# A change to a kernel

A Trainium2 kernel in raw Bass. Each change is traced through the code before it is run; then its result is given, and at the end why.

## The inputs

The reference program's inputs, by name, type and shape:

~~~text
x: float32 [4096, 512]
adj: int32 [4096, 4096]
L0_gnn_W: float32 [8, 512, 64]
L0_gnn_a1: float32 [8, 64]
L0_gnn_a2: float32 [8, 64]
L1_gnn_W: float32 [512, 512]
L1_gnn_a: float32 [1, 8, 128]
L2_gnn_W: float32 [512, 512]
L2_gnn_a_l: float32 [4, 128]
L2_gnn_a_r: float32 [4, 128]
L3_gnn_w_self: float32 [512, 512]
L3_gnn_w_neigh: float32 [512, 512]
~~~

## The kernel

This version passes the check below. Parts that the changes do not touch are left out, as marked.

~~~python
import concourse.bass as bass
from concourse import mybir
from contextlib import ExitStack
# ... lines 4 to 10 stand in the diff
AX = mybir.AxisListType
N = 4096
F = 512
P = 128
NC = N // P
KC = F // P
# ... lines 17 to 27 stand in the diff
    nc.all_engine_barrier()
def free_semaphores(nc, sems):
    nc.clear_and_free_semaphores(sems)
    nc.all_engine_barrier()
class Layer:
# ... lines 33 to 45 stand in the diff
        def sem(name):
            sems.append(nc.alloc_semaphore(name))
            return sems[-1]
# ... lines 49 to 58 stand in the diff
                for b in range(2):
                    sp.wait_ge(converted[b], ONE + t)
                    sp.dma_start(raw[b][:, :], adj[bass.ds((2 * t + b) * P, P), :]).then_inc(loaded[b], 16)
        @block.vector
        def _(dve):
            with dve.Fori(0, NC // 2) as t:
                for b in range(2):
                    dve.wait_ge(loaded[b], ONE + 16 * t + 16)
                    dve.wait_ge(bank_turned[b], ONE + 4 * t)
                    nc.vector.tensor_scalar(one[b][:, :], raw[b][:, :], 0.0, None, ALU.is_gt)\
# ... lines 69 to 96 stand in the diff
class Norm:
    def __init__(self, nc, sb, sem, G):
        self.nc, self.G = nc, G
# ... lines 100 to 110 left out
        self.ready = sem("x_ready")
    def rows(self, dve, g, x, b):
        nc, G, step, base = self.nc, self.G, self.step, ONE + self.STEPS * g
# ... lines 114 to 139 left out
    def rsqrt(self, act, g):
# ... lines 141 to 143 left out
        self.nc.scalar.activation(self.rs0[:, :], self.lnv[:, :], ACT.Exp, scale=-0.5).then_inc(self.rs0_ready, 1)
def add_elu(nc, dve, g, xg, og, neg, sems):
    dve.wait_ge(sems["added"], ONE + 2 * g)
    nc.vector.tensor_scalar(neg[:, :, :], og, 0.0, None, ALU.min).then_inc(sems["neg"], 1)
    nc.vector.scalar_tensor_tensor(xg, og, 0.0, xg, ALU.max, ALU.add).then_inc(sems["added"], 1)
    dve.wait_ge(sems["exp"], ONE + g + 1)
    dve.wait_ge(sems["added"], ONE + 2 * g + 1)
# ... lines 151 to 157 stand in the diff
    LOADS = 16 * (2 if ln else 1)
    ctx = ExitStack()
    with ctx:
        def sb(name, shape, dt):
            return ctx.enter_context(nc.sbuf_tensor(f"{name}_{number}", shape, dt))
        def ps(name, shape, dt):
            return ctx.enter_context(nc.psum_tensor(f"{name}_{number}", shape, dt))
        sems = []
        def sem(name):
            sems.append(nc.alloc_semaphore(f"{name}_{number}"))
            return sems[-1]
        w_sb = sb("w_sb", [P, KC, F], F32)
        wa_tmp = sb("wa_tmp", [P, KC, F], F32)
        a_bc = sb("a_bc", [P, 2, F], F32)
        wa = sb("wa", [P, KC, 2 * H], F32)
        x = sb("x", [P, 2, G, F], F32)
        if ln:
            o = sb("o", [P, 2, G, F], F32)
            neg = wa_tmp
            norm = Norm(nc, sb, sem, G)
            eluw = {k: sem(f"elu_{k}") for k in ("neg", "exp", "added")}
# ... lines 179 to 185 stand in the diff
        rho = sb("rho", [P, G, 2, H], F32)
        vf = [sb(f"vf{b}", [P, H, 2, D + 1], F32) for b in range(2)]
# ... lines 188 to 196 stand in the diff
        x_stored = [sem(f"x_stored{b}") for b in range(2)]
        turned = [sem(f"turned{b}") for b in range(2)]
        xT_ready = sem("xT_ready")
        f_done, f_copied = sem("f_done"), sem("f_copied")
        fT_done, fT_copied, fT_stored = sem("fT_done"), sem("fT_copied"), sem("fT_stored")
        wx_done, rho_step, v_ready = sem("wx_done"), sem("rho_step"), sem("v_ready")
        high_ready, low_ready = sem("high_ready"), sem("low_ready")
        v_stored = [sem(f"v_stored{b}") for b in range(2)]
        rf_step, rf_ready = sem("rf_step"), sem("rf_ready")
        start_at_one(nc, sems)
        block = ctx.enter_context(nc.Block())
# ... lines 208 to 210 left out
        f1_v = f1_dram[0:H, :].rearrange("h (g c p) -> g h c p", c=G, p=P)
        v_v = v_dram[:, 0:H * lay.VW].rearrange("(c p) m -> c p m", p=P)
# ... lines 213 to 230 left out
        def _(dve):
# ... lines 232 to 250 left out
            def values(g):
# ... lines 252 to 260 left out
                for c in range(G):
# ... lines 262 to 268 left out
                    nc.vector.tensor_copy(vf[b][:, :, :, D:D + 1],
# ... lines 270 to 278 stand in the diff
                    layernorm(2 * r + 1, r, 1)
# ... lines 280 to 285 left out
            else:
                with dve.Fori(0, NG) as g:
                    values(g)
# ... lines 289 to 294 stand in the diff
                if elu:
# ... lines 296 to 298 left out
            def turn(g, r, b):
                act.wait_ge(wx_done, ONE + G * g)
                for c in range(G):
                    act.wait_ge(turned[b], ONE + G * r + c + 1)
                    nc.scalar.activation(xT[:, c, :, :], pT[c % 2][:, :, :], ACT.Copy).then_inc(xT_ready, 1)
                act.wait_ge(f_done, ONE + g + 1)
                act.wait_ge(fT_done, ONE + g)
                nc.scalar.activation(fst[:, :, :], pF, ACT.Copy).then_inc(f_copied, 1)
                nc.scalar.activation(f12[:, bass.ds(G * g, G), 0:2 * H], pF, ACT.Copy).then_inc(f_copied, 1)
# ... lines 308 to 318 stand in the diff
                    act.dma_start(v_v[G * g + c], vh[c % 2][:, :, :, :, :].rearrange("p h k s d -> p (h k s d)"))\
                        .then_inc(v_stored[c % 2], 16)
                for c in range(G):
                    b = c % 2
                    act.wait_ge(v_stored[b], ONE + 16 * (2 * g + c // 2))
                    act.wait_ge(v_ready, ONE + 3 * (G * g + c) + 3)
                    nc.scalar.activation(vh[b][:, :, :, 0, :], vf[b][:, :, :, :], ACT.Copy).then_inc(high_ready, 1)
# ... lines 326 to 331 stand in the diff
            def rows(g, r, b):
# ... lines 333 to 335 left out
            rows(0, 0, 0)
# ... lines 337 to 350 left out
                    act.wait_ge(x_stored[b], ONE + 16 * (NG // 2))
# ... lines 352 to 358 stand in the diff
            with pool.Fori(0, NC // 2) as t:
                for b in range(2):
                    pool.wait_ge(high_ready, ONE + 2 * t + b + 1)
                    nc.gpsimd.tensor_tensor(vh[b][:, :, :, 1, :], vf[b][:, :, :, :], vh[b][:, :, :, 0, :], ALU.subtract)\
                        .then_inc(low_ready, 1)
        @block.tensor
        def _(pe):
            def group(g, r, b):
                for c in range(G):
# ... lines 368 to 375 left out
                    for kc in range(KC):
                        last = nc.tensor.transpose(pT[c % 2][:, kc, :], x[:, b, c, kc * P:(kc + 1) * P], ident[:, :])
                    last.then_inc(turned[b], 1)
                pe.wait_ge(f_copied, ONE + 4 * g)
                for c in range(G):
                    pe.wait_ge(xT_ready, ONE + G * g + c + 1)
# ... lines 382 to 414 stand in the diff
            return ctx.enter_context(nc.sbuf_tensor(f"{name}_{number}", shape, dt))
        sems = []
# ... lines 417 to 581 stand in the diff
    ctx = ExitStack()
    with ctx:
        def sb(name, shape, dt):
            return ctx.enter_context(nc.sbuf_tensor(f"{name}_{number}", shape, dt))
        r_bc = sb("r_bc", [P, F], F32)
# ... lines 587 to 593 stand in the diff
    with ctx:
        def sb(name, shape, dt):
            return ctx.enter_context(nc.sbuf_tensor(f"{name}_3a", shape, dt))
        def ps(name, shape, dt):
            return ctx.enter_context(nc.psum_tensor(f"{name}_3a", shape, dt))
        sems = []
        def sem(name):
            sems.append(nc.alloc_semaphore(f"{name}_3a"))
            return sems[-1]
# ... lines 603 to 609 left out
        xT = sb("xT", [P, 2, KC, P], F32)
# ... lines 611 to 614 left out
        pW = [ps(f"pW{b}", [P, F], F32) for b in range(2)]
# ... lines 616 to 620 left out
        turned = [sem(f"turned{b}") for b in range(2)]
# ... lines 622 to 624 left out
        block = ctx.enter_context(nc.Block())
# ... lines 626 to 630 left out
        def _(sp):
            for k, w in enumerate((w_self, w_neigh)):
                sp.dma_start(w_rows[:, k, :, :], w.rearrange("(c p) f -> p c f", p=P)).then_inc(w_loaded, 16)
            with sp.Fori(0, NG // 2) as r:
                for b in range(2):
                    sp.wait_ge(turned[b], ONE + G * r)
                    sp.wait_ge(x_stored[b], ONE + 16 * r)
                    sp.dma_start(x[:, b, :, :], x_v[2 * r + b]).then_inc(x_loaded[b], 16)
                    sp.dma_start(o[:, b, :, :], o_v[2 * r + b]).then_inc(x_loaded[b], 16)
# ... lines 640 to 691 left out
        def _(pe):
# ... lines 693 to 705 left out
            with pe.Fori(0, NG // 2) as r:
                for b in range(2):
                    g = 2 * r + b
                    for c in range(G):
# ... lines 710 to 716 left out
                        last.then_inc(turned[b], 1)
# ... lines 718 to 722 left out
                        for kc in range(KC):
                            last = nc.tensor.matmul(pW[c % 2][:, :], xT[:, c % 2, kc, :], wT[:, kc, :],
# ... lines 725 to 731 stand in the diff
            return ctx.enter_context(nc.sbuf_tensor(f"{name}_3b", shape, dt))
        sems = []
# ... lines 734 to 749 stand in the diff
            dve.wait_ge(split, ONE + 1)
            nc.vector.tensor_tensor(rest[:, 0, :], x0[:, :], parts[:, :, 0], ALU.subtract).then_inc(split, 1)
            dve.wait_ge(split, ONE + 2)
            nc.vector.tensor_copy(parts[:, :, 1], rest[:, 0, :]).then_inc(split, 1)
            dve.wait_ge(split, ONE + 3)
# ... lines 755 to 785 stand in the diff
    with ctx:
        def sb(name, shape, dt):
            return ctx.enter_context(nc.sbuf_tensor(f"{name}_3c", shape, dt))
        sems = []
        def sem(name):
            sems.append(nc.alloc_semaphore(f"{name}_3c"))
            return sems[-1]
# ... lines 793 to 796 left out
        stored = [sem(f"stored{b}") for b in range(2)]
        y_step, added = sem("y_step"), sem("added")
        start_at_one(nc, sems)
        block = ctx.enter_context(nc.Block())
        x_v = x_dram.rearrange("(g c p) f -> g p c f", c=G, p=P)
        y_v = y_dram.rearrange("(g c p) f -> g p c f", c=G, p=P)
        out_v = out.rearrange("(g c p) f -> g p c f", c=G, p=P)
        @block.sync
        def _(sp):
            with sp.Fori(0, NG // 2) as r:
                for b in range(2):
                    sp.wait_ge(stored[b], ONE + 16 * r)
                    sp.dma_start(x[:, b, :, :], x_v[2 * r + b]).then_inc(loaded[b], 16)
                    sp.dma_start(y[:, b, :, :], y_v[2 * r + b]).then_inc(loaded[b], 16)
        @block.scalar
        def _(act):
            with act.Fori(0, NG // 2) as r:
                for b in range(2):
                    g = 2 * r + b
                    norm.rsqrt(act, g)
                    act.wait_ge(norm.ready, ONE + G * g + G)
                    act.dma_start(out_v[g], x[:, b, :, :]).then_inc(stored[b], 16)
            for b in range(2):
                act.wait_ge(stored[b], ONE + 16 * (NG // 2))
        @block.vector
        def _(dve):
            with dve.Fori(0, NG // 2) as r:
                for b in range(2):
                    g = 2 * r + b
                    dve.wait_ge(loaded[b], ONE + 32 * r + 32)
                    for c in range(G):
                        nc.vector.scalar_tensor_tensor(y[:, b, c, :], r_bc[:, :], s_col[:, bass.ds(G * g + c, 1)],
                                                       y[:, b, c, :], ALU.mult, ALU.add).then_inc(y_step, 1)
# ... lines 830 to 833 left out
                    norm.rows(dve, g, x, b)
    free_semaphores(nc, sems)
def gat_kernel(nc, x, adj, W0, a1, a2, W1, a, W2, a_l, a_r, w_self, w_neigh, out):
    def dram(name, shape, dt):
        return nc.dram_tensor(name, shape, dt, kind="Internal").ap()
# ... lines 839 to 857 stand in the diff
            def _(pool):
                nc.gpsimd.memset(ident[:, :], 0.0).then_inc(made, 1)
                nc.gpsimd.memset(ident_bf[:, :], 0.0).then_inc(made, 1)
                pool.wait_ge(made, 2)
                for m in (ident, ident_bf):
                    nc.gpsimd.affine_select(out=m[:, :], in_=m[:, :], compare_op=ALU.not_equal, fill=1.0, base=0,
# ... lines 864 to 883 stand in the diff
    import numpy as np
# ... lines 885 to 897 left out
~~~

## The check

Each version is built for the chip and then run in the instruction-level simulator with its race detector on. The run must end, and the outputs must be finite and agree with the reference within bounds. A version can fail by a data race, a semaphore race, a deadlock, NaN or inf, wrong values, a read of memory that it has not written, or a refusal by the build. The simulator fills memory that was never written with NaN and refuses most reads of bytes that still belong to an earlier tile.

## Change 1, to the kernel above

~~~diff
--- before.py
+++ after.py
@@ -4,7 +4,6 @@
 F32 = mybir.dt.float32
 BF16 = mybir.dt.bfloat16
 F16 = mybir.dt.float16
-I8 = mybir.dt.int8
 I32 = mybir.dt.int32
 ALU = mybir.AluOpType
 ACT = mybir.ActivationFunctionType
@@ -17,11 +16,8 @@
 EPS = 1e-5
 SLOPE = 0.2
 VSCALE = 512.0
-IB = 1024
-NIB = N // IB
-CB = IB // P
-PASSES = 4
 ONE = 1
+TINY = 1e-30
 def start_at_one(nc, sems):
     for s in sems:
         nc.gpsimd.sem_inc(s, ONE)
@@ -33,13 +29,20 @@
     def __init__(self, heads):
         self.H = heads
         self.D = F // heads
-        self.HP = heads // PASSES
         self.VW = 2 * 2 * (self.D + 1)
-def load_adjacency(nc, adj, code, ident_bf):
+        self.CPB = 512 // (2 * (self.D + 1))
+        if self.CPB == 3:
+            self.CPB = 2
+        self.IB = 8 * self.CPB * P
+        self.NIB = N // self.IB
+        self.CB = self.IB // P
+def load_adjacency(nc, adj, mask, mask_dram, ident_bf):
     ctx = ExitStack()
     with ctx:
         raw = [ctx.enter_context(nc.sbuf_tensor(f"adj_raw{b}", [P, N], I32)) for b in range(2)]
         one = [ctx.enter_context(nc.sbuf_tensor(f"adj_one{b}", [P, N], BF16)) for b in range(2)]
+        G = 4
+        odd = [ctx.enter_context(nc.sbuf_tensor(f"adj_odd{b}", [P, NC // 2, G * P], BF16)) for b in range(2)]
         turned = [[ctx.enter_context(nc.psum_tensor(f"adj_turned{b}{g}", [P, 8, P], BF16)) for g in range(4)]
                   for b in range(2)]
         sems = []
@@ -49,10 +52,12 @@
         loaded = [sem(f"adj_loaded{b}") for b in range(2)]
         converted = [sem(f"adj_converted{b}") for b in range(2)]
         bank_turned = [sem(f"adj_bank_turned{b}") for b in range(2)]
-        coded_dve = [sem(f"adj_coded_dve{b}") for b in range(2)]
-        coded_act = [sem(f"adj_coded_act{b}") for b in range(2)]
+        kept = [sem(f"adj_kept{b}") for b in range(2)]
+        staged = [sem(f"adj_staged{b}") for b in range(2)]
+        stored = [sem(f"adj_stored{s}") for s in range(2)]
         start_at_one(nc, sems)
         block = ctx.enter_context(nc.Block())
+        dram_v = mask_dram.rearrange("c p (g i) -> g p c i", i=G * P)
         @block.sync
         def _(sp):
             with sp.Fori(0, NC // 2) as t:
@@ -69,28 +74,34 @@
                         .then_inc(converted[b], 1)
                     for g in range(2):
                         dve.wait_ge(bank_turned[b], ONE + 4 * t + g + 1)
-                        nc.vector.tensor_scalar(code[:, 8 * g:8 * g + 8, bass.ds((2 * t + b) * P, P)],
-                                                turned[b][g][:, :, :], 2.0, -1.0, ALU.mult, ALU.add)\
-                            .then_inc(coded_dve[b], 1)
+                        nc.vector.tensor_copy(mask[:, 8 * g:8 * g + 8, bass.ds((2 * t + b) * P, P)],
+                                              turned[b][g][:, :, :]).then_inc(kept[b], 1)
         @block.scalar
         def _(act):
-            with act.Fori(0, NC // 2) as t:
-                for b in range(2):
-                    for g in range(2, 4):
-                        act.wait_ge(bank_turned[b], ONE + 4 * t + g + 1)
-                        nc.scalar.activation(code[:, 8 * g:8 * g + 8, bass.ds((2 * t + b) * P, P)],
-                                             turned[b][g][:, :, :], ACT.Copy, bias=-1.0, scale=2.0)\
-                            .then_inc(coded_act[b], 1)
+            with act.Fori(0, NC // (2 * G)) as t:
+                for s in range(2):
+                    act.wait_ge(stored[s], ONE + 16 * t)
+                    for c in range(G):
+                        b = c % 2
+                        for g in range(2, 4):
+                            act.wait_ge(bank_turned[b], ONE + 4 * (4 * t + 2 * s + c // 2) + g + 1)
+                            nc.scalar.activation(odd[s][:, 8 * (g - 2):8 * (g - 2) + 8, c * P:(c + 1) * P],
+                                                 turned[b][g][:, :, :], ACT.Copy).then_inc(staged[b], 1)
+                    for b in range(2):
+                        act.wait_ge(staged[b], ONE + 2 * (4 * t + 2 * s + 2))
+                    act.dma_start(dram_v[2 * t + s], odd[s][:, :, :]).then_inc(stored[s], 16)
+            for s in range(2):
+                act.wait_ge(stored[s], ONE + 16 * (NC // (2 * G)))
         @block.tensor
         def _(pe):
             with pe.Fori(0, NC // 2) as t:
                 for b in range(2):
                     pe.wait_ge(converted[b], ONE + t + 1)
-                    pe.wait_ge(coded_dve[b], ONE + 2 * t)
-                    pe.wait_ge(coded_act[b], ONE + 2 * t)
+                    pe.wait_ge(kept[b], ONE + 2 * t)
+                    pe.wait_ge(staged[b], ONE + 2 * t)
                     for g in range(4):
                         for c in range(8):
-                            j = (8 * g + c) * P
+                            j = (2 * (8 * (g % 2) + c) + g // 2) * P
                             last = nc.tensor.transpose(turned[b][g][:, c, :], one[b][:, j:j + P], ident_bf[:, :])
                         last.then_inc(bank_turned[b], 1)
     free_semaphores(nc, sems)
@@ -151,7 +162,7 @@
     nc.vector.scalar_tensor_tensor(xg, neg[:, :, :], -1.0, xg, ALU.add, ALU.add).then_inc(sems["added"], 1)
 def prepare(nc, lay, number, x_in, attn, elu, w, a_src, a_dst, x_out, v_dram, f1_dram, cols, ident):
     H, D = lay.H, lay.D
-    f12, beta, rowf = cols
+    f12, beta, ndelta, rowf = cols
     G = 4
     NG = NC // G
     ln = attn is not None
@@ -179,7 +190,7 @@
             x_ready = norm.ready
         xT = sb("xT", [P, G, KC, P], F32)
         fst = sb("fst", [P, G, 2 * H], F32)
-        fT = sb("fT", [2 * H, G, P], F32)
+        fT = sb("fT", [2 * H, G, P], I32)
         ebd = sb("ebd", [P, G, 2, H], F32)
         ebr = sb("ebr", [P, G, 2, H], BF16)
         rec = sb("rec", [P, G, 2, H], F32)
@@ -188,9 +199,10 @@
         vh = [sb(f"vh{b}", [P, H, 2, 2, D + 1], F16) for b in range(2)]
         rfm = sb("rfm", [P, NC, H, 2], F32)
         pT = [ps(f"pT{b}", [P, KC, P], F32) for b in range(2)]
-        pW = [ps(f"pW{b}", [P, F], F32) for b in range(2)]
+        pW = [ps(f"pW{c}", [P, F], F32) for c in range(G)]
         pF = ps("pF", [P, G, P], F32)[:, :, 0:2 * H]
-        pFT = ps("pFT", [P, G, P], F32)[0:2 * H, :, :]
+        pFT_f = ps("pFT", [P, G, P], F32)[0:2 * H, :, :]
+        pFT = pFT_f.bitcast(I32)
         w_loaded, a_loaded = sem("w_loaded"), sem("a_loaded")
         wa_step, wa_ready = sem("wa_step"), sem("wa_ready")
         x_loaded = [sem(f"x_loaded{b}") for b in range(2)]
@@ -270,9 +282,12 @@
                                           rho[:, c, :, :].rearrange("p k (h o) -> p h k o", o=1)).then_inc(v_ready, 1)
                     dve.wait_ge(wx_done, ONE + G * g + c + 1)
                     for k in range(2):
-                        nc.vector.tensor_tensor(vf[b][:, :, k, 0:D], pW[b][:, :].rearrange("p (h o) -> p h o", h=H),
+                        nc.vector.tensor_tensor(vf[b][:, :, k, 0:D], pW[c][:, :].rearrange("p (h o) -> p h o", h=H),
                                                 rho[:, c, k, :].rearrange("p (h o) -> p h o", o=1).to_broadcast([P, H, D]), ALU.mult)\
                             .then_inc(v_ready, 1)
+                dve.wait_ge(fT_done, ONE + g + 1)
+                dve.wait_ge(fT_stored, ONE + 16 * g)
+                nc.vector.tensor_scalar(fT[:, :, :], pFT, -2, None, ALU.bitwise_and).then_inc(fT_copied, 1)
             if ln:
                 layernorm(0, 0, 0)
                 with dve.Fori(0, NG // 2 - 1) as r:
@@ -289,6 +304,11 @@
             f1 = f12[:, :, 0:H]
             for k, s in enumerate((1.0 - SLOPE, SLOPE - 1.0)):
                 nc.vector.tensor_scalar(rfm[:, :, :, k], f1, s, 0.0, ALU.mult, ALU.min).then_inc(rf_step, 1)
+            f2 = f12[:, :, H:2 * H]
+            nc.vector.tensor_scalar(f2, f2, TINY, None, ALU.add).then_inc(rf_step, 1)
+            nc.vector.tensor_scalar(ndelta[:, :, 0:H], beta[:, :, 1, 0:H], -1.0, None, ALU.mult).then_inc(rf_step, 1)
+            dve.wait_ge(rf_step, ONE + 4)
+            nc.vector.tensor_scalar(f2.bitcast(I32), f2.bitcast(I32), 1, None, ALU.bitwise_or).then_inc(rf_step, 1)
         @block.scalar
         def _(act):
             def rsqrt(g):
@@ -308,11 +328,6 @@
                 act.wait_ge(rho_step, ONE + 4 * g)
                 nc.scalar.activation(ebd[:, :, 0, :], pF[:, :, H:2 * H], ACT.Exp).then_inc(f_copied, 1)
                 nc.scalar.activation(ebd[:, :, 1, :], pF[:, :, H:2 * H], ACT.Exp, scale=SLOPE).then_inc(f_copied, 1)
-                act.wait_ge(fT_done, ONE + g + 1)
-                act.wait_ge(fT_stored, ONE + 16 * g)
-                nc.scalar.activation(fT[:, :, :], pFT, ACT.Copy).then_inc(fT_copied, 1)
-                act.wait_ge(fT_copied, ONE + g + 1)
-                act.dma_start(f1_v[g], fT[0:H, :, :]).then_inc(fT_stored, 16)
             def high(g):
                 def store(c):
                     act.wait_ge(low_ready, ONE + G * g + c + 1)
@@ -326,6 +341,8 @@
                     if c:
                         store(c - 1)
                 store(G - 1)
+                act.wait_ge(fT_copied, ONE + g + 1)
+                act.dma_start(f1_v[g], fT[0:H, :, :].bitcast(F32)).then_inc(fT_stored, 16)
             def store_rows(g, r, b):
                 act.wait_ge(x_ready, ONE + G * (g + 1))
                 act.dma_start(xo_v[g], x[:, b, :, :]).then_inc(x_stored[b], 16)
@@ -352,7 +369,7 @@
             act.wait_ge(fT_stored, ONE + 16 * NG)
             for b in range(2):
                 act.wait_ge(v_stored[b], ONE + 16 * (NC // 2))
-            act.wait_ge(rf_step, ONE + 2)
+            act.wait_ge(rf_step, ONE + 5)
             nc.scalar.activation(rowf[:, :, 0:2 * H], rfm[:, :, :, :].rearrange("p c h k -> p c (h k)"), ACT.Exp).then_inc(rf_ready, 1)
         @block.gpsimd
         def _(pool):
@@ -382,33 +399,31 @@
                     for kc in range(KC):
                         last = nc.tensor.matmul(pF[:, c, :], xT[:, c, kc, :], wa[:, kc, :], start=kc == 0, stop=kc == KC - 1)
                 last.then_inc(f_done, 1)
+                for c in range(G):
+                    if c == 0:
+                        pe.wait_ge(v_ready, ONE + 3 * G * g)
+                    for kc in range(KC):
+                        last = nc.tensor.matmul(pW[c][:, :], xT[:, c, kc, :], w_sb[:, kc, :],
+                                                start=kc == 0, stop=kc == KC - 1)
+                    last.then_inc(wx_done, 1)
                 pe.wait_ge(f_copied, ONE + 4 * g + 1)
                 pe.wait_ge(fT_copied, ONE + g)
                 for c in range(G):
-                    last = nc.tensor.transpose(pFT[:, c, :], fst[:, c, :], ident[:, :])
+                    last = nc.tensor.transpose(pFT_f[:, c, :], fst[:, c, :], ident[:, :])
                 last.then_inc(fT_done, 1)
-                for c in range(G):
-                    if c < 2:
-                        pe.wait_ge(v_ready, ONE + 3 * G * g)
-                    else:
-                        pe.wait_ge(v_ready, ONE + 3 * (G * g + c - 1))
-                    for kc in range(KC):
-                        last = nc.tensor.matmul(pW[c % 2][:, :], xT[:, c, kc, :], w_sb[:, kc, :],
-                                                start=kc == 0, stop=kc == KC - 1)
-                    last.then_inc(wx_done, 1)
             pe.wait_ge(wa_step, ONE + 4)
             with pe.Fori(0, NG // 2) as r:
                 for b in range(2):
                     group(2 * r + b, r, b)
     free_semaphores(nc, sems)
-def attend(nc, lay, number, code, v_dram, f1_dram, attn, cols, ident_bf):
-    H, D, HP, VW = lay.H, lay.D, lay.HP, lay.VW
-    f12, beta, rowf = cols
+def attend(nc, lay, number, mask, mask_dram, v_dram, f1_dram, attn, cols, ident_bf):
+    H, D, VW, IB, NIB, CB, CPB = lay.H, lay.D, lay.VW, lay.IB, lay.NIB, lay.CB, lay.CPB
+    f12, beta, ndelta, rowf = cols
     D1 = D + 1
-    PW = HP * VW
-    BLOCKS = PASSES * NIB
-    PAIRS = NC // 2
-    VL = 8
+    NB = CB // CPB
+    BLOCKS = H * NIB
+    U = 4
+    ROUNDS = NC // U
     ctx = ExitStack()
     with ctx:
         def sb(name, shape, dt):
@@ -417,165 +432,208 @@
         def sem(name):
             sems.append(nc.alloc_semaphore(f"{name}_{number}"))
             return sems[-1]
-        val = sb("val", [P, NC, PW], F16)
-        f1b = [sb(f"f1b{b}", [P, HP, IB], F32) for b in range(2)]
-        mask = [sb(f"mask{b}", [P, IB], BF16) for b in range(2)]
-        y = [sb(f"y{b}", [P, HP, IB], BF16) for b in range(2)]
-        S = [sb(f"S{b}", [P, HP, IB], BF16) for b in range(2)]
-        T = [sb(f"T{b}", [P, HP, IB], BF16) for b in range(2)]
-        part = sb("part", [P, 2, CB, HP, D1], F32)
-        rden = sb("rden", [P, CB, HP], F32)
-        res = part[:, 1, :, :, :].rearrange("p c h d -> p (c h d)")[:, 0:CB * HP * D]\
-            .rearrange("p (c h d) -> p c h d", c=CB, h=HP)
-        acc = ctx.enter_context(nc.psum_tensor(f"acc_{number}", [P, CB, 512], F32))
-        v_loaded = sem("val_loaded")
+        val = sb("val", [P, NC, VW], F16)
+        f1b = [sb(f"f1b{b}", [P, 1, IB], F32) for b in range(2)]
+        odd = [sb(f"odd{k}", [P, IB], BF16) for k in range(U // 2)]
+        y = [sb(f"y{u}", [P, IB], BF16) for u in range(U)]
+        S = [sb(f"S{b}", [P, IB], BF16) for b in range(2)]
+        T = [sb(f"T{b}", [P, IB], BF16) for b in range(2)]
+        part = sb("part", [P, 2, NB, CPB, D1], F32)
+        res = part[:, 1, :, :, :].rearrange("p n q d -> p (n q d)")[:, 0:CB * D]
+        rden = sb("rden", [P, NB, CPB], F32)
+        acc = ctx.enter_context(nc.psum_tensor(f"acc_{number}", [P, NB, 512], F32))
+        v_loaded, v_last_loaded = sem("val_loaded"), sem("val_last_loaded")
         f1_loaded = [sem(f"f1_loaded{b}") for b in range(2)]
-        f1_used = [sem(f"f1_used{b}") for b in range(2)]
-        mask_loaded = [nc.alloc_semaphore(f"mask_loaded{b}_{number}") for b in range(2)]
-        from_zero = list(mask_loaded)
-        y_ready = [sem(f"y_ready{b}") for b in range(2)]
-        z_ready = [sem(f"z_ready{b}") for b in range(2)]
-        st_ready = [sem(f"st_ready{b}") for b in range(2)]
-        st_used = [sem(f"st_used{b}") for b in range(2)]
+        odd_loaded = [sem(f"odd_loaded{k}") for k in range(U // 2)]
+        y_ready = [sem(f"y_ready{u}") for u in range(U)]
+        z_ready = [sem(f"z_ready{u}") for u in range(U)]
+        s_ready = [sem(f"s_ready{u}") for u in range(U)]
+        t_ready = [sem(f"t_ready{u}") for u in range(U)]
+        st_used = [sem(f"st_used{u}") for u in range(U)]
         acc_read, sum_step, res_ready, res_stored = sem("acc_read"), sem("sum_step"), sem("res_ready"), sem("res_stored")
         start_at_one(nc, sems)
         block = ctx.enter_context(nc.Block())
-        v_v = v_dram.rearrange("(q c p) m -> q p c m", c=NC // VL, p=P)
+        v_v = v_dram[:, 0:H * VW].rearrange("(q c p) m -> q p c m", c=U, p=P)
         out_v = attn.rearrange("(b c p) f -> b p c f", c=CB, p=P)
         @block.sync
         def _(sp):
-            def f1_load(m, b):
-                sp.dma_start(f1b[b][:, :, :],
-                             f1_dram[bass.ds(m // NIB * HP, HP), bass.ds(m % NIB * IB, IB)].partition_broadcast(P))\
+            def f1_load(h, ib, b):
+                sp.dma_start(f1b[b][:, :, :], f1_dram[bass.ds(h, 1), ib * IB:(ib + 1) * IB].partition_broadcast(P))\
                     .then_inc(f1_loaded[b], 16)
-            def v_load(p, q):
-                sp.dma_start(val[:, q * (NC // VL):(q + 1) * (NC // VL), :], v_v[q][:, :, bass.ds(p * PW, PW)])\
-                    .then_inc(v_loaded, 16)
-            def store(m):
+            def v_load(h, q):
+                sp.dma_start(val[:, bass.ds(q * U, U), :], v_v[q][:, :, bass.ds(h * VW, VW)])\
+                    .then_inc(v_last_loaded if isinstance(q, int) and q == ROUNDS - 1 else v_loaded, 16)
+            def odd_loads(m, ib, jq):
+                for k in range(U // 2):
+                    sp.wait_ge(z_ready[2 * k + 1], ONE + m * ROUNDS + jq)
+                    sp.dma_start(odd[k][:, :], mask_dram[2 * jq + k][:, ib * IB:(ib + 1) * IB])\
+                        .then_inc(odd_loaded[k], 16)
+            def next_values(h, m, q):
+                for u in range(U):
+                    sp.wait_ge(st_used[u], ONE + m * ROUNDS + q + 1)
+                v_load(h + 1, q)
+            def store(h, ib, m):
                 sp.wait_ge(res_ready, ONE + m + 1)
-                sp.dma_start(out_v[m % NIB][:, :, bass.ds(m // NIB * P, P)],
-                             res.rearrange("p c h d -> p c (h d)")).then_inc(res_stored, 16)
-            f1_load(0, 0)
-            for q in range(VL):
+                sp.dma_start(out_v[ib][:, :, bass.ds(h * D, D)], res.rearrange("p (c d) -> p c d", c=CB)).then_inc(res_stored, 16)
+            def head(h, first, last):
+                for ib in range(NIB):
+                    m = h * NIB + ib
+                    odd_loads(m, ib, 1)
+                    if not (first and ib == 0):
+                        if ib == 0:
+                            next_values(h - 1, m - 1, ROUNDS - 1)
+                            store(h - 1, NIB - 1, m - 1)
+                        else:
+                            store(h, ib - 1, m - 1)
+                        if not (last and ib == NIB - 1):
+                            for u in range(U):
+                                sp.wait_ge(y_ready[u], ONE + ROUNDS * m)
+                            if ib == NIB - 1:
+                                f1_load(h + 1, 0, 0)
+                            else:
+                                f1_load(h, ib + 1, (ib + 1) % 2)
+                    with sp.Fori(2, ROUNDS) as jq:
+                        odd_loads(m, ib, jq)
+                        if ib == NIB - 1 and not last:
+                            next_values(h, m, jq - 2)
+                    if not (last and ib == NIB - 1):
+                        odd_loads(m + 1, (ib + 1) % NIB, 0)
+                        if ib == NIB - 1:
+                            next_values(h, m, ROUNDS - 2)
+            f1_load(0, 0, 0)
+            odd_loads(0, 0, 0)
+            for q in range(ROUNDS):
                 v_load(0, q)
-            f1_load(1, 1)
-            with sp.Fori(0, PASSES - 1) as p:
-                for ib in range(NIB):
-                    m = p * NIB + ib
-                    if ib == NIB - 1:
-                        for q in range(VL):
-                            for b in range(2):
-                                sp.wait_ge(st_used[b], ONE + PAIRS * m + (q + 1) * PAIRS // VL)
-                            v_load(p + 1, q)
-                    sp.wait_ge(f1_used[ib % 2], ONE + p * (NIB // 2) + ib // 2 + 1)
-                    f1_load(m + 2, ib % 2)
-                    store(m)
-            for ib in range(NIB):
-                m = (PASSES - 1) * NIB + ib
-                if ib < NIB - 2:
-                    sp.wait_ge(f1_used[ib % 2], ONE + (PASSES - 1) * (NIB // 2) + ib // 2 + 1)
-                    f1_load(m + 2, ib % 2)
-                store(m)
+            f1_load(0, 1, 1)
+            head(0, True, False)
+            with sp.Fori(1, H - 1) as h:
+                head(h, False, False)
+            head(H - 1, False, True)
+            store(H - 1, NIB - 1, BLOCKS - 1)
             sp.wait_ge(res_stored, ONE + 16 * BLOCKS)
-        @block.gpsimd
-        def _(pool):
-            with pool.Fori(0, PASSES) as p:
-                with pool.Fori(0, NIB) as ib:
-                    with pool.Fori(0, PAIRS) as jj:
-                        for b in range(2):
-                            r = (p * NIB + ib) * PAIRS + jj
-                            pool.wait_ge(z_ready[b], ONE + HP * r)
-                            pool.dma_start(mask[b][:, :], code[:, 2 * jj + b, bass.ds(ib * IB, IB)])\
-                                .then_inc(mask_loaded[b], 16)
         @block.scalar
         def _(act):
-            with act.Fori(0, PASSES) as p:
-                with act.Fori(0, NIB // 2) as i2:
-                    for s in range(2):
-                        act.wait_ge(f1_loaded[s], ONE + 16 * (p * (NIB // 2) + i2) + 16)
-                        with act.Fori(0, PAIRS) as jj:
-                            for b in range(2):
-                                r = (p * NIB + 2 * i2 + s) * PAIRS + jj
-                                act.wait_ge(st_ready[b], ONE + 2 * HP * r)
-                                for h in range(HP):
-                                    nc.scalar.activation(y[b][:, h, :], f1b[s][:, h, :], ACT.Relu,
-                                                         bias=f12[:, 2 * jj + b, bass.ds(H + p * HP + h, 1)])\
-                                        .then_inc(y_ready[b], 1)
-                        for b in range(2):
-                            act.wait_ge(y_ready[b], ONE + HP * PAIRS * (p * NIB + 2 * i2 + s + 1))
-                        act.sem_inc(f1_used[s], 1)
+            def sign(m, s, jq, u):
+                h, R = m // NIB, m * ROUNDS + jq
+                act.wait_ge(s_ready[u], ONE + R)
+                act.wait_ge(t_ready[u], ONE + R)
+                nc.scalar.activation(y[u][:, :], f1b[s][:, 0, :], ACT.Sign, bias=f12[:, U * jq + u, bass.ds(H + h, 1)])\
+                    .then_inc(y_ready[u], 1)
+            def t_part(m, jq):
+                h, R, u = m // NIB, m * ROUNDS + jq, U - 1
+                act.wait_ge(z_ready[u], ONE + R + 1)
+                act.wait_ge(st_used[u - 2], ONE + R + 1)
+                nc.scalar.activation(T[u % 2][:, :], y[u][:, :], ACT.Relu, scale=ndelta[:, U * jq + u, bass.ds(h, 1)])\
+                    .then_inc(t_ready[u], 1)
+            def rounds(m, s, last):
+                for u in range(1, U):
+                    sign(m, s, 0, u)
+                with act.Fori(1, ROUNDS) as jq:
+                    sign(m, s, jq, 0)
+                    t_part(m, jq - 1)
+                    for u in range(1, U):
+                        sign(m, s, jq, u)
+                if not last:
+                    act.wait_ge(f1_loaded[1 - s], ONE + 16 * ((m + 1) // 2) + 16)
+                    sign(m + 1, 1 - s, 0, 0)
+                t_part(m, ROUNDS - 1)
+            act.wait_ge(f1_loaded[0], ONE + 16)
+            sign(0, 0, 0, 0)
+            with act.Fori(0, BLOCKS // 2 - 1) as m2:
+                for s in range(2):
+                    rounds(2 * m2 + s, s, False)
+            for s in range(2):
+                rounds(BLOCKS - 2 + s, s, s == 1)
         @block.vector
         def _(dve):
-            def pair(m, jj):
-                p = m // NIB
-                for b in range(2):
-                    r = m * PAIRS + jj
-                    dve.wait_ge(mask_loaded[b], 16 * r + 16)
-                    for h in range(HP):
-                        dve.wait_ge(y_ready[b], ONE + HP * r + h + 1)
-                        nc.vector.tensor_tensor(y[b][:, h, :], y[b][:, h, :], mask[b][:, :], ALU.min)\
-                            .then_inc(z_ready[b], 1)
-                    dve.wait_ge(st_used[b], ONE + r)
-                    for h in range(HP):
-                        dve.wait_ge(z_ready[b], ONE + HP * r + h + 1)
-                        for k, (M, op) in enumerate(((S, ALU.is_gt), (T, ALU.is_equal))):
-                            nc.vector.tensor_scalar(M[b][:, h, :], y[b][:, h, :], 0.0,
-                                                    beta[:, 2 * jj + b, k, bass.ds(p * HP + h, 1)], op, ALU.mult)\
-                                .then_inc(st_ready[b], 1)
+            def masked(m, jq, u):
+                ib, R = m % NIB, m * ROUNDS + jq
+                if u % 2:
+                    dve.wait_ge(odd_loaded[u // 2], ONE + 16 * R + 16)
+                    chunk = odd[u // 2][:, :]
+                else:
+                    chunk = mask[:, 2 * jq + u // 2, bass.ds(ib * IB, IB)]
+                dve.wait_ge(y_ready[u], ONE + R + 1)
+                nc.vector.tensor_tensor(y[u][:, :], y[u][:, :], chunk, ALU.mult).then_inc(z_ready[u], 1)
+            def matrices(m, jq, u):
+                h, R = m // NIB, m * ROUNDS + jq
+                dve.wait_ge(z_ready[u], ONE + R + 1)
+                dve.wait_ge(st_used[(u + 2) % U], ONE + R + u // 2)
+                nc.vector.tensor_scalar(S[u % 2][:, :], y[u][:, :], 0.0, beta[:, U * jq + u, 0, bass.ds(h, 1)],
+                                        ALU.max, ALU.mult).then_inc(s_ready[u], 1)
+                if u < U - 1:
+                    nc.vector.tensor_scalar(T[u % 2][:, :], y[u][:, :], 0.0, ndelta[:, U * jq + u, bass.ds(h, 1)],
+                                            ALU.min, ALU.mult).then_inc(t_ready[u], 1)
+            def half(m, jq, k, follows):
+                for u in (2 * k, 2 * k + 1):
+                    if u < U - 1:
+                        masked(m, jq, u + 1)
+                    elif follows is not None:
+                        masked(*follows, 0)
+                    matrices(m, jq, u)
             def normalise(m):
-                p, ib = m // NIB, m % NIB
-                for b in range(2):
-                    dve.wait_ge(st_used[b], ONE + PAIRS * m + PAIRS)
+                h, ib = m // NIB, m % NIB
+                for u in range(U):
+                    dve.wait_ge(st_used[u], ONE + ROUNDS * m + ROUNDS)
                 dve.wait_ge(sum_step, ONE + 2 * m)
                 dve.wait_ge(res_stored, ONE + 16 * m)
                 for k in range(2):
                     nc.vector.tensor_tensor(part[:, k, :, :, :],
-                                            acc[:, :, 0:2 * HP * D1].rearrange("p c (h k d) -> p k c h d", k=2, d=D1)[:, k],
-                                            rowf[:, bass.ds(ib * CB, CB), bass.ds(p * 2 * HP, 2 * HP)]
-                                            .rearrange("p c (h k o) -> p k c h o", k=2, o=1)[:, k]
-                                            .to_broadcast([P, CB, HP, D1]), ALU.mult).then_inc(acc_read, 1)
+                                            acc[:, :, 0:CPB * 2 * D1].rearrange("p n (q k d) -> p k n q d", q=CPB, k=2)[:, k],
+                                            rowf[:, bass.ds(ib * CB, CB), bass.ds(2 * h + k, 1)]
+                                            .rearrange("p (n q) o -> p n q o", q=CPB)
+                                            .to_broadcast([P, NB, CPB, D1]), ALU.mult).then_inc(acc_read, 1)
                 dve.wait_ge(acc_read, ONE + 2 * m + 2)
                 nc.vector.tensor_tensor(part[:, 0, :, :, :], part[:, 0, :, :, :], part[:, 1, :, :, :], ALU.add)\
                     .then_inc(sum_step, 1)
                 dve.wait_ge(sum_step, ONE + 2 * m + 1)
                 nc.vector.reciprocal(rden[:, :, :], part[:, 0, :, :, D]).then_inc(sum_step, 1)
                 dve.wait_ge(sum_step, ONE + 2 * m + 2)
-                nc.vector.tensor_tensor(res, part[:, 0, :, :, 0:D],
-                                        rden[:, :, :].rearrange("p c (h o) -> p c h o", o=1).to_broadcast([P, CB, HP, D]),
-                                        ALU.mult).then_inc(res_ready, 1)
-            pair(0, 0)
+                nc.vector.tensor_tensor(res.rearrange("p (n q d) -> p n q d", n=NB, q=CPB), part[:, 0, :, :, 0:D],
+                                        rden[:, :, :].rearrange("p n (q o) -> p n q o", o=1)
+                                        .to_broadcast([P, NB, CPB, D]), ALU.mult).then_inc(res_ready, 1)
+            def rest_of(m, follows):
+                half(m, 0, 1, (m, 1))
+                with dve.Fori(1, ROUNDS - 1) as jq:
+                    half(m, jq, 0, None)
+                    half(m, jq, 1, (m, jq + 1))
+                half(m, ROUNDS - 1, 0, None)
+                half(m, ROUNDS - 1, 1, follows)
+            masked(0, 0, 0)
+            half(0, 0, 0, None)
             with dve.Fori(0, BLOCKS - 1) as m:
-                with dve.Fori(1, PAIRS) as jj:
-                    pair(m, jj)
-                pair(m + 1, 0)
+                rest_of(m, (m + 1, 0))
+                half(m + 1, 0, 0, None)
                 normalise(m)
-            with dve.Fori(1, PAIRS) as jj:
-                pair(BLOCKS - 1, jj)
+            rest_of(BLOCKS - 1, None)
             normalise(BLOCKS - 1)
         @block.tensor
         def _(pe):
+            def sums(m, jq):
+                R = m * ROUNDS + jq
+                for u in range(U):
+                    for k, (M, ready) in enumerate(((S, s_ready), (T, t_ready))):
+                        pe.wait_ge(ready[u], ONE + R + 1)
+                        for c in range(CB):
+                            at = (2 * (c % CPB) + k) * D1
+                            for part_of in range(2):
+                                v0 = (2 * k + part_of) * D1
+                                last = nc.tensor.matmul(acc[:, c // CPB, at:at + D1], M[u % 2][:, c * P:(c + 1) * P],
+                                                        val[:, U * jq + u, v0:v0 + D1], start=False, stop=False,
+                                                        skip_group_check=True)
+                    last.then_inc(st_used[u], 1)
             with pe.Fori(0, BLOCKS) as m:
                 pe.wait_ge(acc_read, ONE + 2 * m)
-                pe.wait_ge(v_loaded, ONE + 16 * VL * (m // NIB + 1))
-                for c in range(CB):
-                    nc.tensor.matmul(acc[:, c, 510:512], ident_bf[:, :], ident_bf[:, 0:2], start=True, stop=True,
+                pe.wait_ge(v_loaded, ONE + 16 * (ROUNDS - 1) * (m // NIB + 1))
+                for n in range(NB):
+                    nc.tensor.matmul(acc[:, n, 510:512], ident_bf[:, :], ident_bf[:, 0:2], start=True, stop=True,
                                      skip_group_check=True)
-                with pe.Fori(0, PAIRS) as jj:
-                    for b in range(2):
-                        r = m * PAIRS + jj
-                        for h in range(HP):
-                            for k, M in enumerate((S, T)):
-                                pe.wait_ge(st_ready[b], ONE + 2 * HP * r + 2 * h + k + 1)
-                                for c in range(CB):
-                                    at = (2 * h + k) * D1
-                                    for part_of in range(2):
-                                        v0 = (2 * (2 * h + k) + part_of) * D1
-                                        last = nc.tensor.matmul(acc[:, c, at:at + D1], M[b][:, h, c * P:(c + 1) * P],
-                                                                val[:, 2 * jj + b, v0:v0 + D1], start=False, stop=False,
-                                                                skip_group_check=True)
-                        last.then_inc(st_used[b], 1)
-    free_semaphores(nc, sems + from_zero)
-def last_layer(nc, x_in, attn, w_self, w_neigh, code, y_dram, x_dram, out, ident, ident_bf):
+                with pe.Fori(0, ROUNDS - 1) as jq:
+                    sums(m, jq)
+                pe.wait_ge(v_last_loaded, ONE + 16 * (m // NIB + 1))
+                sums(m, ROUNDS - 1)
+    free_semaphores(nc, sems)
+def last_layer(nc, x_in, attn, w_self, w_neigh, mask, mask_dram, y_dram, x_dram, out, ident, ident_bf):
     number = 3
     G = 4
     NG = NC // G
@@ -587,7 +645,7 @@
         x0 = sb("x0", [P, NC], F32)
         s_col = sb("s_col", [P, NC], F32)
         self_product(nc, G, NG, x_in, attn, w_self, w_neigh, y_dram, x_dram, ident, r_bc, x0)
-        neighbour_sums(nc, code, ident_bf, x0, s_col)
+        neighbour_sums(nc, mask, mask_dram, ident_bf, x0, s_col)
         combine(nc, G, NG, y_dram, x_dram, r_bc, s_col, out)
 def self_product(nc, G, NG, x_in, attn, w_self, w_neigh, y_dram, x_dram, ident, r_bc, x0):
     ctx = ExitStack()
@@ -725,7 +783,7 @@
                                                     start=kc == 0, stop=kc == KC - 1)
                         last.then_inc(y_done, 1)
     free_semaphores(nc, sems)
-def neighbour_sums(nc, code, ident_bf, x0, s_col):
+def neighbour_sums(nc, mask, mask_dram, ident_bf, x0, s_col):
     ctx = ExitStack()
     with ctx:
         def sb(name, shape, dt):
@@ -734,16 +792,21 @@
         def sem(name):
             sems.append(nc.alloc_semaphore(f"{name}_3b"))
             return sems[-1]
-        CUT = 2432
         parts = sb("parts", [P, NC, 3], BF16)
         rest = sb("rest", [P, 2, NC], F32)
-        ones = [sb(f"ones{b}", [P, N], BF16) for b in range(2)]
+        odd = [sb(f"odd{b}", [P, N], BF16) for b in range(2)]
         acc = ctx.enter_context(nc.psum_tensor("acc_3b", [P, NC, 16], F32))
-        split, dve_ones, act_ones = sem("split"), sem("dve_ones"), sem("act_ones")
+        split, summed = sem("split"), sem("summed")
+        odd_loaded = [sem(f"odd_loaded{b}") for b in range(2)]
         used = [sem(f"used{b}") for b in range(2)]
-        summed = sem("summed")
         start_at_one(nc, sems)
         block = ctx.enter_context(nc.Block())
+        @block.sync
+        def _(sp):
+            with sp.Fori(0, NC // 4) as t:
+                for b in range(2):
+                    sp.wait_ge(used[b], ONE + t)
+                    sp.dma_start(odd[b][:, :], mask_dram[2 * t + b]).then_inc(odd_loaded[b], 16)
         @block.vector
         def _(dve):
             nc.vector.tensor_copy(parts[:, :, 0], x0[:, :]).then_inc(split, 1)
@@ -755,31 +818,23 @@
             nc.vector.tensor_tensor(rest[:, 1, :], rest[:, 0, :], parts[:, :, 1], ALU.subtract).then_inc(split, 1)
             dve.wait_ge(split, ONE + 4)
             nc.vector.tensor_copy(parts[:, :, 2], rest[:, 1, :]).then_inc(split, 1)
-            with dve.Fori(0, NC // 2) as t:
-                for b in range(2):
-                    dve.wait_ge(used[b], ONE + t)
-                    nc.vector.tensor_scalar(ones[b][:, 0:CUT], code[:, 2 * t + b, 0:CUT], 0.0, None, ALU.max).then_inc(dve_ones, 1)
             for b in range(2):
-                dve.wait_ge(used[b], ONE + NC // 2)
+                dve.wait_ge(used[b], ONE + NC // 4)
             nc.vector.tensor_reduce(s_col[:, :], acc[:, :, 0:3], AX.X, ALU.add).then_inc(summed, 1)
-        @block.scalar
-        def _(act):
-            with act.Fori(0, NC // 2) as t:
-                for b in range(2):
-                    act.wait_ge(used[b], ONE + t)
-                    nc.scalar.activation(ones[b][:, CUT:N], code[:, 2 * t + b, CUT:N], ACT.Relu).then_inc(act_ones, 1)
         @block.tensor
         def _(pe):
+            def chunk(stationary, j):
+                for c in range(NC):
+                    last = nc.tensor.matmul(acc[:, c, 0:3], stationary[:, c * P:(c + 1) * P], parts[:, j, :],
+                                            start=False, stop=False, skip_group_check=True)
+                return last
             nc.tensor.matmul(acc[:, NC - 1, 14:16], ident_bf[:, :], ident_bf[:, 0:2], start=True, stop=True, skip_group_check=True)
             pe.wait_ge(split, ONE + 5)
-            with pe.Fori(0, NC // 2) as t:
-                for b in range(2):
-                    pe.wait_ge(dve_ones, ONE + 2 * t + b + 1)
-                    pe.wait_ge(act_ones, ONE + 2 * t + b + 1)
-                    for c in range(NC):
-                        last = nc.tensor.matmul(acc[:, c, 0:3], ones[b][:, c * P:(c + 1) * P], parts[:, 2 * t + b, :],
-                                                start=False, stop=False, skip_group_check=True)
-                    last.then_inc(used[b], 1)
+            with pe.Fori(0, NC // 4) as t:
+                for b in range(2):
+                    chunk(mask[:, 2 * t + b, :], 4 * t + 2 * b)
+                    pe.wait_ge(odd_loaded[b], ONE + 16 * t + 16)
+                    chunk(odd[b], 4 * t + 2 * b + 1).then_inc(used[b], 1)
     free_semaphores(nc, sems)
 def combine(nc, G, NG, y_dram, x_dram, r_bc, s_col, out):
     ctx = ExitStack()
@@ -839,19 +894,21 @@
     f1_dram = dram("f1_rows", (8, N), F32)
     v_dram = dram("values", (N, 8 * 4 * 65), F16)
     attn = dram("attended", (N, F), F32)
+    mask_dram = dram("mask_odd", (NC // 2, P, N), BF16)
     y_dram = dram("self_products", (N, F), F32)
     rows = [dram(f"rows{k}", (N, F), F32) for k in range(2)]
     ctx = ExitStack()
     with ctx:
         def sb(name, shape, dt):
             return ctx.enter_context(nc.sbuf_tensor(name, shape, dt))
-        code = sb("code", [P, NC, N], I8)
+        mask = sb("mask", [P, NC // 2, N], BF16)
         f12 = sb("f12", [P, NC, 16], F32)
         beta = sb("beta", [P, NC, 2, 8], BF16)
         rowf = sb("rowf", [P, NC, 16], F32)
+        ndelta = sb("ndelta", [P, NC, 8], F32)
         ident = sb("ident", [P, P], F32)
         ident_bf = sb("ident_bf", [P, P], BF16)
-        cols = (f12, beta, rowf)
+        cols = (f12, beta, ndelta, rowf)
         made = ctx.enter_context(nc.semaphore("ident_made"))
         with nc.Block() as block:
             @block.gpsimd
@@ -864,20 +921,20 @@
                                             pattern=[[-1, P]], channel_multiplier=1).then_inc(made, 1)
                 pool.wait_ge(made, 4)
         eight, four = Layer(8), Layer(4)
-        load_adjacency(nc, adj, code, ident_bf)
+        load_adjacency(nc, adj, mask, mask_dram, ident_bf)
         w0 = [W0[:, k * P:(k + 1) * P, :].rearrange("h k o -> k h o") for k in range(KC)]
         w1 = [W1[k * P:(k + 1) * P, :] for k in range(KC)]
         w2 = [W2[k * P:(k + 1) * P, :] for k in range(KC)]
         flat = [a1.rearrange("h o -> (h o)"), a2.rearrange("h o -> (h o)")]
         prepare(nc, eight, 0, x, None, False, w0, *flat, None, v_dram, f1_dram, cols, ident)
-        attend(nc, eight, 0, code, v_dram, f1_dram, attn, cols, ident_bf)
+        attend(nc, eight, 0, mask, mask_dram, v_dram, f1_dram, attn, cols, ident_bf)
         flat = [a[0, :, k * 64:(k + 1) * 64] for k in range(2)]
         prepare(nc, eight, 1, x, attn, False, w1, *flat, rows[0], v_dram, f1_dram, cols, ident)
-        attend(nc, eight, 1, code, v_dram, f1_dram, attn, cols, ident_bf)
+        attend(nc, eight, 1, mask, mask_dram, v_dram, f1_dram, attn, cols, ident_bf)
         flat = [m.rearrange("h o -> (h o)") for m in (a_l, a_r)]
         prepare(nc, four, 2, rows[0], attn, True, w2, *flat, rows[1], v_dram, f1_dram, cols, ident)
-        attend(nc, four, 2, code, v_dram, f1_dram, attn, cols, ident_bf)
-        last_layer(nc, rows[1], attn, w_self, w_neigh, code, y_dram, rows[0], out, ident, ident_bf)
+        attend(nc, four, 2, mask, mask_dram, v_dram, f1_dram, attn, cols, ident_bf)
+        last_layer(nc, rows[1], attn, w_self, w_neigh, mask, mask_dram, y_dram, rows[0], out, ident, ident_bf)
 _INS = ['x', 'adj', 'L0_gnn_W', 'L0_gnn_a1', 'L0_gnn_a2', 'L1_gnn_W', 'L1_gnn_a', 'L2_gnn_W', 'L2_gnn_a_l', 'L2_gnn_a_r',
         'L3_gnn_w_self', 'L3_gnn_w_neigh']
 def kernel(**inputs):
~~~

### Trace

1. The diff, in order.
- Constants: `I8`, `IB`, `PASSES` go; `TINY` arrives. `Layer` computes `CPB`, `IB`, `NIB`, `CB`.
- `load_adjacency`: even chunks go to `mask` in SBUF, odd chunks through `odd[s]` to `mask_dram`; semaphores `kept`, `staged`, `stored`.
- `prepare`: four `pW` banks, int32 `fT`, the fT copy moved to DVE, PE order changed, `f2` altered in place, `ndelta` made.
- `attend`: new loops over one head and `IB` columns, four y slots, split value loads, Sign instead of Relu.
- `neighbour_sums`: reads `mask` and `mask_dram` directly.
- `gat_kernel`: new tensors.

2. Shapes. Eight heads: D=64, D1=65, 512//130=3, set to 2; IB=2048, NIB=2, CB=16, NB=8, BLOCKS=16. Four heads: D1=129, CPB=1, IB=1024, NIB=4, CB=8, NB=8, BLOCKS=16. `acc` takes 8 banks. Columns used are 260 or 258, below the opener's 510:512.

3. Does SBUF hold it? Persistent: 131072+2048+1024+2048+1024+512+256 = 137984. Attend with eight heads: val 16640, f1b 16384, odd 8192, y 16384, S and T 16384, part 8320, rden 64, so 82368; total 220352. The Trainium skill (SBUF page) gives 229376 active and about 212992 after descriptor scratch. The old attend held 136960 + 33280+16384+4096+24576+8320+64 = 223680 and built, so the limit in force is above that. Load phase: 137984+32768+16384+32768 = 219904. Both are below the old peak. `prepare` grows only by the 1024 of `ndelta`; norm's buffers are left out. Its named buffers come to roughly 83.4 KB with `ln`.

4. PSUM in `prepare`: pT 2, pW 4, pF 1, pFT 1, exactly 8 banks. Load phase: eight 2 KiB bf16 tiles, unchanged.

5. Load phase. `j = (2 * (8 * (g % 2) + c) + g // 2) * P`: g=1,c=0 gives chunk 16, kept at mask index 8; g=3,c=7 gives chunk 31, odd index 15. ACT at t=0,s=1,c=3 waits `bank_turned[1]` for 4*3+g+1, pair 3, as produced. After s=1, `staged` must reach ONE+8: four pairs times two. PE at pair t waits ONE+2t on both copies, which covers bank reuse. `odd[s]` reuse waits `stored[s]`, and each DMA follows both `staged` waits. `dram_v[7]` is the last of g=8. The ends drain `stored`.

6. `prepare`, PE order. pW for group g waits `v_ready` ONE+12g, all reads of the four banks by group g-1. Then transposes wait `f_copied` 4g+1 and `fT_copied` g. DVE's fT copy waits `fT_done` g+1 and `fT_stored` 16g; ACT stores after `fT_copied` g+1 in `high`. Could ACT's `high(g)` starve DVE? It waits for something DVE does right after the last v of that group; PE needs only ACT's `turn(g)`, which must already be issued since v needs `rho`. `fT_stored` for g-1 comes from `high(g-1)`, whose value work DVE needed already. No cycle on the printed lines.

7. Is the int32 path legal? DVE reads PSUM at 4 bytes and writes SBUF; bitwise operations pass raw bits (the Trainium skill, DVE operands page, raw-bit mode). f1 gets low bit 0 and f2 low bit 1, so f1 = -f2 cannot hold and Sign never sees zero; `TINY` covers f2=0 before the OR.

8. `ndelta` reads `beta`. Which wait orders DVE's last `beta` write before it? That page set says a DVE queue does not make a read after write safe, so a semaphore is required. The `beta` writes and `rho_step` waits lie in left-out lines 252 to 268. The printed ACT wait `rho_step, ONE + 4 * g` shows four counted steps per group, but not the DVE wait. The deciding lines are left out. The f2 OR waits `rf_step` 4, which is all four earlier increments; `rowf` waits 5.

9. Attend, y cycle. Sign(u) for round R waits `s_ready` and `t_ready` ONE+R, the last readers. `masked` waits `y_ready` R+1 and, for odd u, `odd_loaded` 16R+16. S[0] serves u=0 and 2: u=0 waits `st_used[2]` R, u=2 waits `st_used[0]` R+1; u=1 and 3 likewise. ACT's T[1] for u=3 waits `st_used[1]` R+1, and DVE's u=1 T write waits `st_used[3]` R. Those close every overwrite. Values: y=-1 gives -1*ndelta=beta on DVE and Relu(beta) on ACT; y=0 gives 0 in both.

10. Does the cycle run? DVE at u=3 of round jq first needs Sign(jq+1,0), which ACT issues before `t_part(m, jq)`. That T part needs z of u=3, already issued, and PE's u=1. At a block end ACT waits for the next f1: for m=1 to 2 the SP loads f1b[0] after `y_ready` ≥ ONE+8, so block 0 has finished, and the awaited count is 16*(2//2)+16=32, the second load of f1b[0]. It runs.

11. SP at block m: `odd_loads(m, ib, 1)` waits `z_ready[3]` 8m+1, produced after `normalise(m-1)`. That one waits `res_stored` 16(m-1), store m-2, issued one block earlier. PE of block m waits `acc_read` 2m from `normalise(m-1)`, while DVE before it needs only `st_used` up to 8m. No cycle. Last block, m=15: no f1, odd or value loads for a further block.

12. Values. q=0..5 in the register loop, 6 at the end, 7 at the next head: `v_loaded` gains 7*16 per head and `v_last_loaded` 16, as PE awaits. Chunk q is overwritten only after all four `st_used` of its round in the head's last block. Next-head increments start after PE passed the current wait.

13. `normalise`: `rowf` column 2h+k matches "(h k)"; acc order q,k,d matches `at`; chunk n*CPB+q matches c. `res` lies in part[1], 1024 of 1040 elements, written after the sum; the next block's part writes wait for `res_stored`. The opener clears bits over each bank, so later non-start matmuls overwrite then add.

14. `neighbour_sums`: mask[2t+b] pairs with parts 4t+2b, odd with 4t+2b+1. `used[b]` is awaited at ONE+t by SP and ONE+8 at the end. Complete.

15. Weighing: every printed count agrees. The riskiest accesses are the in-place `y`, closed by `y_ready`, `z_ready`, `s_ready` and `t_ready`, and the shared T[1] across ACT and DVE, closed by `st_used[1]` and `st_used[3]`; the remaining doubt is the hidden wait behind `beta`, plus norm's space. A pass is forecast.

Verdict before the run: it passes the check (chance of passing: 82 in 100).

### Result

The version passed the check.

## Why change 1 passed

A near version failed with a semaphore race:

~~~text
SemaphoreRace: PE (I-11261) waits for semaphore $101 val_loaded_0 >= 17, which can be met by SP (I-1182) (incremented it to 17) and also by SP (I-1189) (incremented it to 129): on hardware the wait may pass after either.
~~~

From that version to this one:

~~~diff
--- before.py
+++ after.py
@@ -443,5 +443,5 @@
         rden = sb("rden", [P, NB, CPB], F32)
         acc = ctx.enter_context(nc.psum_tensor(f"acc_{number}", [P, NB, 512], F32))
-        v_loaded = sem("val_loaded")
+        v_loaded, v_last_loaded = sem("val_loaded"), sem("val_last_loaded")
         f1_loaded = [sem(f"f1_loaded{b}") for b in range(2)]
         odd_loaded = [sem(f"odd_loaded{k}") for k in range(U // 2)]
@@ -462,5 +462,6 @@
                     .then_inc(f1_loaded[b], 16)
             def v_load(h, q):
-                sp.dma_start(val[:, bass.ds(q * U, U), :], v_v[q][:, :, bass.ds(h * VW, VW)]).then_inc(v_loaded, 16)
+                sp.dma_start(val[:, bass.ds(q * U, U), :], v_v[q][:, :, bass.ds(h * VW, VW)])\
+                    .then_inc(v_last_loaded if isinstance(q, int) and q == ROUNDS - 1 else v_loaded, 16)
             def odd_loads(m, ib, jq):
                 for k in range(U // 2):
@@ -609,23 +610,27 @@
         @block.tensor
         def _(pe):
+            def sums(m, jq):
+                R = m * ROUNDS + jq
+                for u in range(U):
+                    for k, (M, ready) in enumerate(((S, s_ready), (T, t_ready))):
+                        pe.wait_ge(ready[u], ONE + R + 1)
+                        for c in range(CB):
+                            at = (2 * (c % CPB) + k) * D1
+                            for part_of in range(2):
+                                v0 = (2 * k + part_of) * D1
+                                last = nc.tensor.matmul(acc[:, c // CPB, at:at + D1], M[u % 2][:, c * P:(c + 1) * P],
+                                                        val[:, U * jq + u, v0:v0 + D1], start=False, stop=False,
+                                                        skip_group_check=True)
+                    last.then_inc(st_used[u], 1)
             with pe.Fori(0, BLOCKS) as m:
                 pe.wait_ge(acc_read, ONE + 2 * m)
+                pe.wait_ge(v_loaded, ONE + 16 * (ROUNDS - 1) * (m // NIB + 1))
                 for n in range(NB):
                     nc.tensor.matmul(acc[:, n, 510:512], ident_bf[:, :], ident_bf[:, 0:2], start=True, stop=True,
                                      skip_group_check=True)
-                with pe.Fori(0, ROUNDS) as jq:
-                    pe.wait_ge(v_loaded, ONE + 16 * (ROUNDS * (m // NIB) + jq + 1))
-                    R = m * ROUNDS + jq
-                    for u in range(U):
-                        for k, (M, ready) in enumerate(((S, s_ready), (T, t_ready))):
-                            pe.wait_ge(ready[u], ONE + R + 1)
-                            for c in range(CB):
-                                at = (2 * (c % CPB) + k) * D1
-                                for part_of in range(2):
-                                    v0 = (2 * k + part_of) * D1
-                                    last = nc.tensor.matmul(acc[:, c // CPB, at:at + D1], M[u % 2][:, c * P:(c + 1) * P],
-                                                            val[:, U * jq + u, v0:v0 + D1], start=False, stop=False,
-                                                            skip_group_check=True)
-                        last.then_inc(st_used[u], 1)
+                with pe.Fori(0, ROUNDS - 1) as jq:
+                    sums(m, jq)
+                pe.wait_ge(v_last_loaded, ONE + 16 * (m // NIB + 1))
+                sums(m, ROUNDS - 1)
     free_semaphores(nc, sems)
 def last_layer(nc, x_in, attn, w_self, w_neigh, mask, mask_dram, y_dram, x_dram, out, ident, ident_bf):
~~~

The near version broke in the value loading. At the start SP issues eight `v_load(0, q)` with no wait between them. The near version put all eight on `val_loaded`, and PE waited inside the round loop, in head 0, for ONE + 16 * (jq + 1). The message shows the first such wait, `>= 17`, met by I-1182 (to 17) or I-1189 (to 129 = 1 + 8 * 16). These are likely the first and last of the eight loads.

The rule comes from the message and from the Trainium skill's DMA page: DMAs in flight on one semaphore with no wait between them can fill each other's count, so a wait on it for less than the total of all of them does not prove which data landed.

In this version seven loads per head count on `v_loaded`. PE waits once per block for `ONE + 16 * (ROUNDS - 1) * (m // NIB + 1)`, 113 in head 0, the full sum. The eighth counts on `v_last_loaded`, the only load in flight on that semaphore: 17 in head 0, before the last `sums`.

The next head's loads cannot fill either count early. `next_values` waits for all four `st_used` of its round in the head's last block. By then PE has passed that block's `v_loaded` wait and, for chunk 7, its `v_last_loaded` wait.

The simulator accepted this; no run on a chip is shown.

The trace in hindsight. Step 12 decided it. It counts 7*16 per head on `v_loaded` and 16 on `v_last_loaded`, and places the next head's increments after the waits. It does not state the rule that partial counts of shared DMAs are unsafe, and step 15 named the shared `y` and T[1] as riskiest instead.

Step 8, the order behind `beta`, rested on left-out lines, as did the norm space in step 3 and part of step 6. The pass settles for the checker that space sufficed and that no race on `beta` was reported; it does not show the hidden wait.

To carry over. When several DMAs are in flight on one semaphore, check that each wait asks for the sum of all of them, and that every later increment is ordered after that wait or after the increments that it counts.
